# A change to a kernel

A Trainium2 kernel in Tile for eight cores. Each change is traced through the code before it is run; then its result is given, and at the end why.

## The inputs

From the reference program:

~~~python
kernel_name = 'mk_audio_tower_d1_tok_audfeat2048_r4_64c16b'
~~~

The reference program's inputs, by name, type and shape, before any split over the cores:

~~~text
x: bfloat16 [64, 96, 512]
L0_attn_Wq: bfloat16 [2048, 512]
L0_attn_Wk: bfloat16 [512, 512]
L0_attn_Wv: bfloat16 [512, 512]
L0_attn_Wo: bfloat16 [512, 2048]
L0_attn_qn_w: bfloat16 [128]
L0_attn_kn_w: bfloat16 [128]
L0_ffn_w1: bfloat16 [1408, 512]
L0_ffn_w2: bfloat16 [1408, 512]
L0_ffn_w3: bfloat16 [512, 1408]
~~~

## The kernel

This version passes the check below. Lines that stand in the diff are not repeated here, as marked.

~~~python
import numpy as np
import concourse.tile as tile
from concourse import mybir
F32 = mybir.dt.float32
BF = mybir.dt.bfloat16
F16 = mybir.dt.float16
I32 = mybir.dt.int32
AF = mybir.ActivationFunctionType
OP = mybir.AluOpType
AX = mybir.AxisListType
GRP = [list(range(8))]
R8 = ("core_a", "core_b", "hbm")
def input_shard_spec():
    return {
        "x": (R8, None, None),
        "L0_attn_Wq": (R8, None),
        "L0_attn_Wk": (("core_a", "core_b"), "hbm"),
        "L0_attn_Wv": (R8, None),
        "L0_attn_Wo": (None, R8),
        "L0_ffn_w1": ("hbm", ("core_a", "core_b")),
# ... lines 21 to 43 stand in the diff
    ident_d = nc.inline_tensor(ident_np.astype(bf), name="identc")
    mk = np.zeros((32, 640), np.float32)
    for t in range(32):
        mk[t, t:128:32] = 1.0
        for r in range(16):
            mk[t, 128 + 32 * r + t + 1 : 128 + 32 * r + 32] = -3.0e38
    mask_d = nc.inline_tensor(mk.astype(bf), name="maskc")
    bo = np.zeros((128, 4), np.float32)
    for b in range(4):
        bo[32 * b : 32 * b + 32, b] = 1.0
    bo_d = nc.inline_tensor(bo.astype(bf), name="blkones")
    x = ins["x"]
    out = outs[0]
    from contextlib import ExitStack
    with ExitStack() as es:
        cp = es.enter_context(tc.sbuf_pool(name="cp", bufs=1))
        wk = es.enter_context(tc.sbuf_pool(name="wk", bufs=2))
        psS = es.enter_context(tc.psum_pool(name="psS", bufs=2))
        psG = es.enter_context(tc.psum_pool(name="psG", bufs=2))
        def bigps(name, dt=F32, n=512):
            return psS.tile([128, 2, n], dt, name=name, tag="S")
        def psA(shape, name, dt=F32):
            return psG.tile(shape, dt, name=name, tag="GA")
        def psB(shape, name, dt=F32):
            return psG.tile(shape, dt, name=name, tag="GB")
        PS = (psA, psB)
# ... lines 70 to 80 stand in the diff
        nc.vector.memset(onesf[:], 1.0)
        om = cp.tile([128, 128], BF, name="om")
        nc.vector.memset(om[:], 1.0 / 512)
        nhalf = cp.tile([128, 16], F32, name="nhalf")
        nc.vector.memset(nhalf[:], -0.5)
        vT = cp.tile([128, 4, 8, 33], BF, name="vT")
        nc.vector.memset(vT[:, :, :, 32:33], 1.0)
        pg = cp.tile([128, 4], F32, name="pg")
# ... lines 89 to 100 stand in the diff
            nc.sync.dma_start(out=xt[32 * i : 32 * i + 32, g], in_=x[b].rearrange("(w c) t -> c w t", w=3))
        for b in range(8):
            ldx(b)
        nc.scalar.dma_start(out=wqn[:], in_=ins["L0_attn_Wq"].rearrange("(a p) f -> p a f", p=128))
# ... lines 105 to 112 stand in the diff
        I = ident[:, 0, :]
# ... lines 114 to 131 stand in the diff
                shared_outs=[eA[:], eG[:], eO[:], eF[0][:], eF[1][:], e3[:], *[t[:] for r in ey for t in r]],
                sems=10,
            )
        )
        S = cc.sems
# ... lines 137 to 148 stand in the diff
            for d in range(4):
# ... lines 150 to 285 stand in the diff
            rc = wk.tile([128, 4, 1], F32, name="rcs", bufs=1)
            nc.vector.reciprocal(rc[:], po[:, :, 32:33])
            nc.vector.tensor_tensor(hT[g][:, :, 32 * i : 32 * i + 32], po[:, :, 0:32], rc[:].to_broadcast([128, 4, 32]), OP.mult)
        def layernorm(g, src, y):
            ps = PS[g]
            pm = ps([128, 128], "pm")
            for d in range(4):
                nc.tensor.matmul(pm[:], om[:], src[:, d, :], start=(d == 0), stop=(d == 3))
            xc = wk.tile([128, 4, 128], BF, name="xc")
# ... lines 295 to 316 stand in the diff
                        if hb < 4:
                            hd = 4 * hb + j
                            w = eA[:, hd // 2, d * 256 + (hd % 2) * 128 : d * 256 + (hd % 2) * 128 + 128]
# ... lines 320 to 394 stand in the diff
                ctx = wk.tile([128, 16, 4, 32], F16, name="ctx1", tag="pT")
            for b in range(4):
                pc = ps([128, 16, 32], "pc")
                sl = slice(32 * b, 32 * b + 32)
                for gg in range(4):
                    nc.tensor.matmul(pc[:, 4 * gg : 4 * gg + 4, :], v[sl, gg, :], pTa[sl, gg, :], start=True, stop=True)
                if b % 2 == 0:
# ... lines 402 to 418 stand in the diff
                p = bigps("pf")
                for w in range(2):
                    wv = eF[w][:].rearrange("p (d h) f -> p d (h f)", d=4)
# ... lines 422 to 473 stand in the diff
~~~

## The check

Each version is built for the chip and then run in the instruction-level simulator with its race detector on. The run must end, and the outputs must be finite and agree with the reference within bounds. A version can fail by a data race, a semaphore race, a deadlock, NaN or inf, wrong values, a read of memory that it has not written, or a refusal by the build. The simulator fills memory that was never written with NaN and refuses most reads of bytes that still belong to an earlier tile. Tile gives a tile its slot at its first write; tiles of one tag take their slots in the order in which the code first writes them, while other ready work may be reordered; a deadlock over slots is found when the kernel is built.

## Change 1, to the kernel above

~~~diff
--- before.py
+++ after.py
@@ -21,23 +21,19 @@
         "L0_ffn_w2": ("hbm", ("core_a", "core_b")),
         "L0_ffn_w3": (R8, None),
     }
-def _rope_mats():
+def _rope_tab():
     inv = 1.0 / 10000.0 ** (np.arange(0, 128, 2, dtype=np.float32) / 128)
-    m = np.zeros((128, 32, 128), np.float32)
-    i = np.arange(64)
-    for t in range(32):
-        f = (np.float32(t) * inv).astype(np.float32)
-        c, s = np.cos(f), np.sin(f)
-        m[i, t, i] = c
-        m[i + 64, t, i + 64] = c
-        m[i + 64, t, i] = -s
-        m[i, t, i + 64] = s
+    f = (np.arange(32, dtype=np.float32)[None, :] * inv[:, None]).astype(np.float32)
+    c, s = np.cos(f), np.sin(f)
+    m = np.zeros((128, 32, 2), np.float32)
+    m[0:64, :, 0], m[0:64, :, 1] = c, s
+    m[64:128, :, 0], m[64:128, :, 1] = -s, c
     return m
 def kernel(tc, ins, outs):
     import ml_dtypes
     nc = tc.nc
     bf = ml_dtypes.bfloat16
-    rope_d = nc.inline_tensor(_rope_mats().reshape(128, 4096).astype(np.float16), name="ropec")
+    rope_d = nc.inline_tensor(_rope_tab().reshape(128, 64).astype(np.float16), name="ropec")
     ident_np = np.zeros((128, 256), np.float32)
     ident_np[:, 0:128] = np.eye(128)
     ident_np[:, 128:256] = 2 * np.eye(128)
@@ -70,11 +66,13 @@
         wu = cp.tile([128, 1], F32, name="wu")
         nc.vector.memset(wu[:], 0.0)
         wu2 = cp.tile([128, 1], F32, name="wu2")
-        nc.scalar.activation(wu2[:], wu[:], AF.Exp)
         ident = cp.tile([128, 2, 128], BF, name="ident")
         mask = cp.tile([32, 640], BF, name="mask")
         bones = cp.tile([128, 4], BF, name="bones")
-        sx = wk.tile([128, 2, 2, 512], BF, name="sx", tag="rope", bufs=1)
+        rtab = cp.tile([128, 32, 2], F16, name="rtab")
+        rdiag = cp.tile([128, 64], F16, name="rdiag")
+        rope = cp.tile([128, 32, 2, 64], F16, name="rope")
+        ropev = rope[:].rearrange("p t a f -> p t (a f)")
         ones = cp.tile([128, 128], BF, name="ones")
         nc.vector.memset(ones[:], 1.0)
         onesf = cp.tile([128, 128], F32, name="onesf")
@@ -89,12 +87,11 @@
         nc.vector.memset(pg[:], 0.0)
         xt = cp.tile([128, 2, 3, 512], BF, name="xt")
         xq, xk, xv = xt[:, :, 0, :], xt[:, :, 1, :], xt[:, :, 2, :]
-        wqn = cp.tile([128, 2, 512], BF, name="wqn")
+        wqn = cp.tile([128, 2, 512], BF, name="wqn", tag="wq")
         wkn = cp.tile([128, 256], BF, name="wkn")
         wvn = cp.tile([64, 512], BF, name="wvn")
         w12n = cp.tile([88, 2, 8, 128], BF, name="w12n")
-        w3n = cp.tile([64, 1408], BF, name="w3n")
-        won = cp.tile([128, 4, 256], BF, name="won")
+        won = cp.tile([128, 4, 256], BF, name="won", tag="wo")
         nw = cp.tile([128, 2], BF, name="nw")
         def ldx(b):
             g, i = divmod(b, 4)
@@ -105,8 +102,10 @@
         nc.scalar.dma_start(out=ident[:], in_=ident_d[:, :].rearrange("p (a f) -> p a f", a=2))
         nc.scalar.dma_start(out=wkn[:], in_=ins["L0_attn_Wk"][:, :])
         nc.scalar.dma_start(out=wvn[:], in_=ins["L0_attn_Wv"][:, :])
+        nc.scalar.activation(wu2[:], wu[:], AF.Exp)
+        nc.sync.dma_start(out=bones[:], in_=bo_d[:, :])
         nc.sync.dma_start(out=won[:], in_=ins["L0_attn_Wo"].rearrange("(a p) f -> p a f", p=128))
-        nc.sync.dma_start(out=bones[:], in_=bo_d[:, :])
+        nc.sync.dma_start(out=rtab[:], in_=rope_d[:, :].rearrange("p (t a) -> p t a", a=2))
         nc.sync.dma_start(out=nw[:, 0:1], in_=ins["L0_attn_qn_w"].rearrange("(p o) -> p o", o=1))
         nc.sync.dma_start(out=nw[:, 1:2], in_=ins["L0_attn_kn_w"].rearrange("(p o) -> p o", o=1))
         nc.sync.dma_start(out=mask[:], in_=mask_d[:, :])
@@ -114,18 +113,19 @@
         I2 = ident[:, 1, :]
         Ih = cp.tile([128, 128], F16, name="Ih")
         nw1 = cp.tile([128, 2], F32, name="nw1")
-        mA = cp.tile([128, 1536], BF, name="mA")
+        mA = cp.tile([128, 1536], BF, name="mA", tag="mA")
         eA = cp.tile([128, 8, 1536], BF, name="eA")
         mG = cp.tile([128, 4], F32, name="mG")
         eG = cp.tile([128, 8, 4], F32, name="eG")
         mO = cp.tile([128, 2, 512], BF, name="mO")
         eO = cp.tile([128, 8, 2, 512], BF, name="eO")
-        mF = [cp.tile([128, 704], BF, name=f"mF{w}") for w in range(2)]
+        mF1 = cp.tile([128, 704], BF, name="mF1")
         eF = [cp.tile([128, 8, 704], BF, name=f"eF{w}") for w in range(2)]
-        m3 = cp.tile([128, 11, 64], BF, name="m3")
         e3 = cp.tile([128, 8, 11, 64], BF, name="e3")
         my = [[cp.tile([128, 256], BF, name=f"my{g}{h}") for h in range(2)] for g in range(2)]
         ey = [[cp.tile([128, 8, 256], BF, name=f"ey{g}{h}") for h in range(2)] for g in range(2)]
+        gam = cp.tile([128, 4], F32, name="gam")
+        thr = cp.tile([128, 2, 4], F32, name="thr")
         cc = es.enter_context(
             tc.collective(
                 replica_groups=GRP,
@@ -137,12 +137,25 @@
         def bcast(e, m, sem, pat):
             inc = cc.remote_dma_broadcast_einops(e[:], m[:], remote_sem=sem, repeat=pat)
             cc.wait_inc(sem, inc, acquire=[e[:]])
-        def qkv_prep():
+        SC = float(1.0 / np.sqrt(32.0))
+        hT = [cp.tile([128, 4, 128], BF, name=f"hT{g}") for g in range(2)]
+        y1 = [cp.tile([128, 4, 128], F16, name=f"y1{g}") for g in range(2)]
+        vv = [cp.tile([128, 4, 128], F16, name=f"v{g}") for g in range(2)]
+        uq = [cp.tile([128, 80, 32], BF, name="uqA"), None]
+        sq = [cp.tile([128, 80, 32], BF, name="sqA"), None]
+        h2 = [cp.tile([128, 4, 128], BF, name=f"h2{g}") for g in range(2)]
+        y2 = [cp.tile([128, 4, 128], F16, name=f"y2{g}") for g in range(2)]
+        def warm(n):
+            pw = psA([128, 512], "pw")
+            for _ in range(n):
+                nc.tensor.matmul(pw[:, 0:256], om[:], onesf[:].bitcast(BF), start=True, stop=True)
+        def q_prep():
             pt = psB([128, 4, 256], "ptq", BF)
             for d in range(4):
                 for a in range(2):
                     nc.tensor.transpose(pt[:, d, a * 128 : (a + 1) * 128], wqn[:, a, d * 128 : (d + 1) * 128], I)
             nc.vector.tensor_copy(mA[:, 0:1024], pt[:].rearrange("p d f -> p (d f)"))
+        def kv_prep():
             pt = psB([128, 512], "ptk", BF)
             for d in range(2):
                 nc.tensor.transpose(pt[:, d * 128 : (d + 1) * 128], wkn[:, d * 128 : (d + 1) * 128], I)
@@ -150,136 +163,102 @@
                 nc.tensor.transpose(pt[:, 256 + d * 64 : 256 + (d + 1) * 64], wvn[:, d * 128 : (d + 1) * 128], I[0:64, 0:64])
             nc.vector.tensor_copy(mA[:, 1024:1536], pt[:])
             bcast(eA, mA, S[0], "R p f -> S p R f")
-        def late_loads():
+            w3n = cp.tile([64, 1408], BF, name="w3n", tag="wq")
             nc.vector.memset(w12n[0:1, 0, 0, 0:1], 0.0)
             nc.vector.memset(w12n[0:1, 1, 0, 0:1], 0.0)
             nc.vector.memset(w3n[0:1, 0:1], 0.0)
             nc.sync.dma_start(out=w12n[:, 0], in_=ins["L0_ffn_w1"].rearrange("(a p) f -> p a f", p=88))
             nc.sync.dma_start(out=w12n[:, 1], in_=ins["L0_ffn_w2"].rearrange("(a p) f -> p a f", p=88))
             nc.sync.dma_start(out=w3n[:], in_=ins["L0_ffn_w3"][:, :])
-        def rope_load():
-            r = wk.tile([128, 32, 128], F16, name="rope", tag="rope", bufs=1)
-            nc.sync.dma_start(out=r[:], in_=rope_d[:, :].rearrange("p (a f) -> p a f", a=32))
-            return r
-        def gamma_sums():
-            for w in range(2):
-                ab = wk.tile([88, 1024], BF, name="ab", tag="qt", bufs=1)
-                nc.scalar.activation(ab[:], w12n[:, w].rearrange("p a f -> p (a f)"), AF.Abs, accum_out=pg[0:88, w : w + 1])
-            ab = wk.tile([64, 1408], BF, name="ab3", tag="qt", bufs=1)
-            nc.scalar.activation(ab[:], w3n[:], AF.Abs, accum_out=pg[0:64, 2:3])
-            pgt = psB([128, 4], "pgt")
-            nc.tensor.matmul(pgt[:], onesf[:], pg[:], start=True, stop=True)
-            nc.vector.tensor_copy(mG[:], pgt[:])
-            bcast(eG, mG, S[1], "R p f -> S p R f")
+            return w3n
+        def rope_build():
+            nc.vector.tensor_tensor(rdiag[:], ident[:, 0, 0:64], ident[:, 0, 64:128], OP.add)
+            for c in range(4):
+                sl = slice(8 * c, 8 * c + 8)
+                nc.gpsimd.tensor_tensor(
+                    rope[:, sl],
+                    rdiag[:].unsqueeze(1).unsqueeze(1).to_broadcast([128, 8, 2, 64]),
+                    rtab[:, sl].unsqueeze(3).to_broadcast([128, 8, 2, 64]),
+                    OP.mult,
+                )
         def wo_prep():
             pt = psB([128, 2, 512], "pto", BF)
             for i in range(2):
                 for a in range(4):
                     nc.tensor.transpose(pt[:, i, a * 128 : (a + 1) * 128], won[:, a, i * 128 : (i + 1) * 128], I)
             nc.vector.tensor_copy(mO[:], pt[:])
-            bcast(eO, mO, S[2], "R p d f -> S p R d f")
-        def ffn_prep():
-            gam = cp.tile([128, 4], F32, name="gam")
-            nc.vector.tensor_reduce(gam[:], eG[:].rearrange("p r f -> p f r"), AX.X, OP.add)
-            thr = cp.tile([128, 2, 4], F32, name="thr")
-            n = 1.0 / (1408 * 512)
-            nc.vector.tensor_scalar(thr[:, 0, :], gam[:], 0.5 * n, 0.5e-8, OP.mult, OP.add)
-            nc.vector.tensor_scalar(thr[:, 1, :], gam[:], -0.5 * n, -0.5e-8, OP.mult, OP.add)
-            for w in range(2):
-                t = wk.tile([88, 8, 128], BF, name="qt", tag="qt", bufs=1)
-                nc.vector.tensor_scalar(t[:], w12n[:, w], thr[0:88, 0, w : w + 1], None, OP.is_gt)
-                nc.vector.tensor_scalar(w12n[:, w], w12n[:, w], thr[0:88, 1, w : w + 1], None, OP.is_lt)
-                nc.vector.tensor_tensor(t[:], w12n[:, w], t[:], OP.subtract)
-                pt = bigps(f"ptw{w}", BF, 352)
-                ptv = pt[:].rearrange("p a f -> p (a f)")
-                for a in range(8):
-                    nc.tensor.transpose(ptv[:, a * 88 : (a + 1) * 88], t[:, a, :], I[0:88, 0:88])
-                nc.vector.tensor_copy(mF[w][:], ptv)
-                bcast(eF[w], mF[w], S[3 + w], "R p f -> S p R f")
-            q3 = wk.tile([64, 1408], BF, name="q3", tag="qt", bufs=1)
-            nc.vector.tensor_scalar(q3[:], w3n[:], thr[0:64, 0, 2:3], None, OP.is_gt)
-            nc.vector.tensor_scalar(w3n[:], w3n[:], thr[0:64, 1, 2:3], None, OP.is_lt)
-            nc.vector.tensor_tensor(q3[:], w3n[:], q3[:], OP.subtract)
-            pt = bigps("ptw3", BF, 352)
-            ptv = pt[:].rearrange("p a f -> p (a f)").rearrange("p (a f) -> p a f", f=64)
-            for a in range(11):
-                nc.tensor.transpose(ptv[:, a, :], q3[:, a * 128 : (a + 1) * 128], I[0:64, 0:64])
-            nc.vector.tensor_copy(m3[:], ptv)
-            bcast(e3, m3, S[5], "R p a f -> S p R a f")
         def vtrans(g):
             pt = psB([128, 4, 128], f"ptv{g}", BF)
             for sb in range(4):
                 nc.tensor.transpose(pt[:, sb, :], xv[:, g, sb * 128 : (sb + 1) * 128], I)
             nc.vector.tensor_copy(vT[:, :, 4 * g : 4 * g + 4, 0:32], pt[:].rearrange("p s (b c) -> p s b c", b=4))
-        SC = float(1.0 / np.sqrt(32.0))
-        hT = [cp.tile([128, 4, 128], BF, name=f"hT{g}") for g in range(2)]
-        y1 = [cp.tile([128, 4, 128], F16, name=f"y1{g}") for g in range(2)]
-        uq = [None, None]
-        sq = [None, None]
-        vv = [cp.tile([128, 4, 128], F16, name=f"v{g}") for g in range(2)]
-        uq[0] = cp.tile([128, 80, 32], BF, name="uqA")
-        sq[0] = cp.tile([128, 80, 32], BF, name="sqA")
+        mb = cp.tile([128, 4], BF, name="mb")
+        fl = cp.tile([1, 1], I32, name="fl")
         def bound():
+            pn = psA([128, 2, 2, 16], "pn")
             for g in range(2):
-                nc.gpsimd.tensor_tensor(sx[:, g], xt[:, g, 0:2, :], xt[:, g, 0:2, :], OP.mult)
-            pn = psA([128, 2, 2, 4, 4], "pn")
+                sx = wk.tile([128, 2, 512], BF, name="sx", tag="qt", bufs=2)
+                nc.vector.tensor_tensor(sx[:], xt[:, g, 0:2, :], xt[:, g, 0:2, :], OP.mult)
+                for w in range(2):
+                    for tb in range(4):
+                        nc.tensor.matmul(pn[:, g, w, 4 * tb : 4 * tb + 4], sx[:, w, tb * 128 : (tb + 1) * 128], bones[:], start=True, stop=True)
+                nc.vector.tensor_reduce(mb[:, 2 * g : 2 * g + 2], pn[:, g], AX.X, OP.max)
+                yield
+            pm = psA([1, 2, 2, 128], "pmb")
             for g in range(2):
                 for w in range(2):
-                    for tb in range(4):
-                        nc.tensor.matmul(pn[:, w, g, tb, :], sx[:, g, w, tb * 128 : (tb + 1) * 128], bones[:], start=True, stop=True)
-            mb = cp.tile([128, 2], BF, name="mb")
-            nc.vector.tensor_reduce(mb[:], pn[:].rearrange("p w g t b -> p w (g t b)"), AX.X, OP.max)
-            pm = psA([1, 2, 128], "pmb")
-            for w in range(2):
-                nc.tensor.matmul(pm[:, w, :], mb[:, w : w + 1], I, start=True, stop=True)
+                    nc.tensor.matmul(pm[:, w, g, :], mb[:, 2 * g + w : 2 * g + w + 1], I, start=True, stop=True)
             m2 = cp.tile([1, 2], F32, name="m2")
-            nc.vector.tensor_reduce(m2[:], pm[:], AX.X, OP.max)
+            nc.vector.tensor_reduce(m2[:], pm[:].rearrange("p w g f -> p w (g f)"), AX.X, OP.max)
             m3_ = cp.tile([1, 1], F32, name="m3_")
             nc.vector.tensor_tensor(m3_[:], m2[:, 0:1], m2[:, 1:2], OP.mult)
-            fl = cp.tile([1, 1], I32, name="fl")
             nc.vector.tensor_scalar(fl[:], m3_[:], 50000.0, None, OP.is_le)
-            return fl
-        def tok(pr):
+            yield
+        pTs, pos = {}, {}
+        def s_tile(n):
+            pr, sb = divmod(n, 4)
             g, i0 = divmod(2 * pr, 4)
-            pT = wk.tile([128, 4, 2, 512], BF, name="pT")
-            for sb in range(4):
-                p = bigps("s2")
-                for j in range(2):
-                    sl = slice(32 * (i0 + j), 32 * (i0 + j) + 32)
-                    nc.tensor.matmul(p[:, j, :], xk[sl, g, sb * 128 : (sb + 1) * 128], xq[sl, g, :], start=True, stop=True)
-                nc.scalar.activation(pT[:, sb], p[:], AF.Exp, scale=SC)
-            po = psB([128, 2, 4, 33], "po")
+            if sb == 0:
+                pTs[pr] = wk.tile([128, 4, 2, 512], BF, name="pT")
+            p = bigps("s2")
+            for j in range(2):
+                sl = slice(32 * (i0 + j), 32 * (i0 + j) + 32)
+                nc.tensor.matmul(p[:, j, :], xk[sl, g, sb * 128 : (sb + 1) * 128], xq[sl, g, :], start=True, stop=True)
+            nc.scalar.activation(pTs[pr][:, sb], p[:], AF.Exp, scale=SC)
+        def pv(n):
+            pr, sb = divmod(n, 4)
+            g, i0 = divmod(2 * pr, 4)
+            if sb == 0:
+                pos[pr] = psB([128, 2, 4, 33], "po")
+            po, pT = pos[pr], pTs[pr]
             for j in range(2):
                 for tb in range(4):
-                    for sb in range(4):
-                        nc.tensor.matmul(po[:, j, tb, :], pT[:, sb, j, tb * 128 : (tb + 1) * 128], vT[:, sb, 2 * pr + j, :], start=(sb == 0), stop=(sb == 3))
-            rc = wk.tile([128, 2, 4, 1], F32, name="rc")
-            nc.vector.reciprocal(rc[:], po[:, :, :, 32:33])
-            for j in range(2):
-                i = i0 + j
-                nc.vector.tensor_tensor(hT[g][:, :, 32 * i : 32 * i + 32], po[:, j, :, 0:32], rc[:, j].to_broadcast([128, 4, 32]), OP.mult)
+                    first = sb == 0 and j == 0 and tb == 0
+                    nc.tensor.matmul(po[:, j, tb, :], pT[:, sb, j, tb * 128 : (tb + 1) * 128], vT[:, sb, 2 * pr + j, :], start=first, stop=(sb == 3), skip_group_check=True)
+            if sb == 3:
+                rc = wk.tile([128, 2, 4, 1], F32, name="rc")
+                nc.vector.reciprocal(rc[:], po[:, :, :, 32:33])
+                for j in range(2):
+                    i = i0 + j
+                    nc.vector.tensor_tensor(hT[g][:, :, 32 * i : 32 * i + 32], po[:, j, :, 0:32], rc[:, j].to_broadcast([128, 4, 32]), OP.mult)
         def tok_slow(b):
             g, i = divmod(b, 4)
             qs, ks = xq[32 * i : 32 * i + 32, g, :], xk[32 * i : 32 * i + 32, g, :]
             mx = wk.tile([128, 4], F32, name="mx", bufs=1)
-            for h in range(2):
-                p = bigps("s1")
-                for j in range(2):
-                    tb = 2 * h + j
-                    nc.tensor.matmul(p[:, j, :], qs[:, tb * 128 : (tb + 1) * 128], ks, start=True, stop=True)
-                nc.vector.tensor_reduce(mx[:, 2 * h : 2 * h + 2], p[:], AX.X, OP.max, negate=True)
+            for tb in range(4):
+                p = psA([128, 512], "s1")
+                nc.tensor.matmul(p[:], qs[:, tb * 128 : (tb + 1) * 128], ks, start=True, stop=True)
+                nc.vector.tensor_reduce(mx[:, tb : tb + 1], p[:], AX.X, OP.max, negate=True)
             dg = wk.tile([128, 4, 128], BF, name="dg", bufs=1)
             for tb in range(4):
                 nc.vector.tensor_scalar(dg[:, tb, :], I, mx[:, tb : tb + 1], None, OP.mult)
-            pT = wk.tile([128, 4, 512], BF, name="pTs", tag="pT")
-            for h in range(2):
-                p = bigps("s2")
-                for j in range(2):
-                    sb = 2 * h + j
-                    nc.tensor.matmul(p[:, j, :], ks[:, sb * 128 : (sb + 1) * 128], qs, start=True, stop=False)
-                    nc.tensor.matmul(p[:, j, :], ones[:], dg[:].rearrange("p a f -> p (a f)"), start=False, stop=True)
-                nc.scalar.activation(pT[:, 2 * h : 2 * h + 2, :], p[:], AF.Exp, scale=SC)
-            po = psB([128, 4, 33], "po")
+            pT = wk.tile([128, 4, 512], BF, name="pTs", tag="ctx", bufs=1)
+            for sb in range(4):
+                p = psA([128, 512], "s3")
+                nc.tensor.matmul(p[:], ks[:, sb * 128 : (sb + 1) * 128], qs, start=True, stop=False)
+                nc.tensor.matmul(p[:], ones[:], dg[:].rearrange("p a f -> p (a f)"), start=False, stop=True)
+                nc.scalar.activation(pT[:, sb, :], p[:], AF.Exp, scale=SC)
+            po = psB([128, 4, 33], "pos")
             for tb in range(4):
                 for sb in range(4):
                     nc.tensor.matmul(po[:, tb, :], pT[:, sb, tb * 128 : (tb + 1) * 128], vT[:, sb, b, :], start=(sb == 0), stop=(sb == 3))
@@ -295,22 +274,56 @@
             nc.vector.tensor_tensor(xc[:], src[:], pm[:].unsqueeze(1).to_broadcast([128, 4, 128]), OP.subtract)
             s2 = wk.tile([128, 4, 128], BF, name="s2q")
             nc.vector.tensor_tensor(s2[:], xc[:], xc[:], OP.mult)
-            pv = ps([128, 1], "pv")
+            yield
+            pv_ = ps([128, 1], "pv")
             for d in range(4):
-                nc.tensor.matmul(pv[:], s2[:, d, :], om[:, 0:1], start=(d == 0), stop=(d == 3))
+                nc.tensor.matmul(pv_[:], s2[:, d, :], om[:, 0:1], start=(d == 0), stop=(d == 3))
             va = wk.tile([128, 1], F32, name="va")
-            nc.vector.tensor_scalar(va[:], pv[:], 1e-5, None, OP.add)
+            nc.vector.tensor_scalar(va[:], pv_[:], 1e-5, None, OP.add)
             rs = wk.tile([128, 1], F32, name="rs")
             nc.gpsimd.tensor_tensor(rs[:], va[:], nhalf[:, 0:1], OP.pow)
+            yield
             dg = wk.tile([128, 128], BF, name="dgl")
             nc.vector.tensor_scalar(dg[:], I, rs[:], None, OP.mult)
             pb = ps([128, 128], "pbl")
             nc.tensor.matmul(pb[:], ones[:], dg[:], start=True, stop=True)
             nc.vector.tensor_tensor(y[:], xc[:], pb[:].unsqueeze(1).to_broadcast([128, 4, 128]), OP.mult)
+            yield
+        krs, rqs = {}, {}
         def qkv(g):
             ps = PS[g]
             y = y1[g]
-            for hb in [4, 0, 1, 2, 3]:
+            if g == 1:
+                uq[1] = wk.tile([128, 80, 32], BF, name="uqB", tag="pT")
+                sq[1] = wk.tile([128, 80, 32], BF, name="sqB", tag="pT")
+            u, s2 = uq[g], sq[g]
+            st = {}
+            def kchain(n):
+                if n == 0:
+                    pss = bigps("pssk")
+                    for kg in range(4):
+                        nc.tensor.matmul(pss[:, 1, kg : kg + 1], s2[:, 64 + 4 * kg : 68 + 4 * kg, :], ones[:, 0:1], start=True, stop=True)
+                    for t in range(32):
+                        nc.tensor.matmul(pss[:, 0, t * 16 : t * 16 + 16], ropev[:, t, :], u[:, 64:80, t], start=True, stop=True)
+                    ss = wk.tile([128, 4], F32, name="ssk")
+                    nc.vector.tensor_scalar(ss[:], pss[:, 1, 0:4], 1.0 / 128, 1e-6, OP.mult, OP.add)
+                    rk = wk.tile([128, 4], F32, name="rk")
+                    nc.gpsimd.tensor_tensor(rk[:], ss[:], nhalf[:, 0:4], OP.pow)
+                    st["kr0"] = wk.tile([128, 16, 32], F16, name="kr0", bufs=1)
+                    nc.scalar.copy(st["kr0"][:], pss[:, 0, :].rearrange("p (t h) -> p h t", h=16))
+                    st["rk"] = rk
+                elif n == 1:
+                    dk = wk.tile([128, 4, 128], F16, name="dk", bufs=1)
+                    for kg in range(4):
+                        nc.vector.tensor_scalar(dk[:, kg, :], I, st["rk"][:, kg : kg + 1], None, OP.mult)
+                    st["dk"] = dk
+                else:
+                    prk = bigps("prk")
+                    nc.tensor.matmul(prk[:, 0, :], ones[:], st["dk"][:].rearrange("p a f -> p (a f)"), start=True, stop=True)
+                    kr = wk.tile([128, 16, 32], F16, name="kr")
+                    nc.vector.tensor_tensor(kr[:].rearrange("p h t -> p (h t)"), st["kr0"][:].rearrange("p h t -> p (h t)"), prk[:, 0, :], OP.mult)
+                    krs[g] = kr
+            for n, hb in enumerate([4, 0, 1, 2, 3]):
                 p = ps([128, 4, 128], "pq")
                 for j in range(4):
                     for d in range(4):
@@ -320,75 +333,75 @@
                         else:
                             w = eA[:, 2 * j + d // 2, 1024 + (d % 2) * 128 : 1152 + (d % 2) * 128]
                         nc.tensor.matmul(p[:, j, :], w, y[:, d, :], start=(d == 0), stop=(d == 3))
+                    if j == 1:
+                        yield
                 c = 0 if hb < 4 else 1
                 src = p[:].rearrange("p h (b t) -> p h b t", b=4)
                 pat = "p (b h) t -> p h b t" if hb < 4 else "p (h b) t -> p h b t"
                 sl = slice(16 * hb, 16 * hb + 16)
-                nc.vector.tensor_scalar(uq[g][:, sl, :].rearrange(pat, b=4), src, nw1[:, c : c + 1], None, OP.mult)
-                nc.scalar.activation(sq[g][:, sl, :].rearrange(pat, b=4), src, AF.Square)
+                if g == 1 and n % 2 == 1:
+                    nc.scalar.activation(u[:, sl, :].rearrange(pat, b=4), src, AF.Copy, scale=nw1[:, c : c + 1])
+                else:
+                    nc.vector.tensor_scalar(u[:, sl, :].rearrange(pat, b=4), src, nw1[:, c : c + 1], None, OP.mult)
+                nc.scalar.activation(s2[:, sl, :].rearrange(pat, b=4), src, AF.Square)
+                if 1 <= n <= 3:
+                    kchain(n - 1)
+                yield
             pvv = ps([128, 512], "pvv")
             for d in range(4):
                 nc.tensor.matmul(pvv[:], y[:, d, :], eA[:, :, 1280 + d * 64 : 1344 + d * 64], start=(d == 0), stop=(d == 3))
             nc.scalar.copy(vv[g][:].rearrange("p g d -> p (g d)"), pvv[:])
-        def attn_a(g):
+            yield
+        def attn(g):
             ps = PS[g]
-            u, s2 = uq[g], sq[g]
-            pss = ps([128, 20], "pss")
-            for kg in range(4):
-                nc.tensor.matmul(pss[:, kg : kg + 1], s2[:, 64 + 4 * kg : 68 + 4 * kg, :], ones[:, 0:1], start=True, stop=True)
+            u, s2, v = uq[g], sq[g], vv[g]
+            pss = ps([128, 16], "pss")
             for k in range(16):
-                nc.tensor.matmul(pss[:, 4 + k : 5 + k], s2[:, 4 * k : 4 * k + 4, :], ones[:, 0:1], start=True, stop=True)
-            ss = wk.tile([128, 20], F32, name="ss")
-            nc.vector.tensor_scalar(ss[:, 0:4], pss[:, 0:4], 1.0 / 128, 1e-6, OP.mult, OP.add)
-            nc.vector.tensor_scalar(ss[:, 4:20], pss[:, 4:20], 128e-6, None, OP.add)
-            rk = wk.tile([128, 4], F32, name="rk")
-            nc.gpsimd.tensor_tensor(rk[:], ss[:, 0:4], nhalf[:, 0:4], OP.pow)
+                nc.tensor.matmul(pss[:, k : k + 1], s2[:, 4 * k : 4 * k + 4, :], ones[:, 0:1], start=True, stop=True)
+            ss = wk.tile([128, 16], F32, name="ss")
+            nc.vector.tensor_scalar(ss[:], pss[:], 128e-6, None, OP.add)
             rq = wk.tile([128, 16, 1], F32, name="rq")
-            nc.gpsimd.tensor_tensor(rq[:].rearrange("p a o -> p (a o)"), ss[:, 4:20], nhalf[:], OP.pow)
-            pkr = ps([128, 32, 16], "pkr")
-            for t in range(32):
-                nc.tensor.matmul(pkr[:, t, :], rope[:, t, :], u[:, 64:80, t], start=True, stop=True)
-            kr0 = wk.tile([128, 16, 32], F16, name="kr0", bufs=1)
-            nc.scalar.copy(kr0[:], pkr[:].rearrange("p t h -> p h t"))
-            dk = wk.tile([128, 4, 128], F16, name="dk", bufs=1)
-            for kg in range(4):
-                nc.vector.tensor_scalar(dk[:, kg, :], I, rk[:, kg : kg + 1], None, OP.mult)
-            prk = ps([128, 512], "prk")
-            nc.tensor.matmul(prk[:], ones[:], dk[:].rearrange("p a f -> p (a f)"), start=True, stop=True)
-            kr = wk.tile([128, 16, 32], F16, name="kr")
-            nc.vector.tensor_tensor(kr[:].rearrange("p h t -> p (h t)"), kr0[:].rearrange("p h t -> p (h t)"), prk[:], OP.mult)
+            nc.gpsimd.tensor_tensor(rq[:].rearrange("p a o -> p (a o)"), ss[:], nhalf[:], OP.pow)
+            yield
             qr = wk.tile([128, 64, 32], F16, name="qr")
             for tb in range(4):
                 p = ps([128, 8, 64], "pqr")
                 for t in range(8):
-                    nc.tensor.matmul(p[:, t, :], rope[:, tb * 8 + t, :], u[:, 0:64, tb * 8 + t], start=True, stop=True)
-                nc.scalar.copy(qr[:, :, tb * 8 : tb * 8 + 8], p[:].rearrange("p t h -> p h t"))
+                    nc.tensor.matmul(p[:, t, :], ropev[:, tb * 8 + t, :], u[:, 0:64, tb * 8 + t], start=True, stop=True)
+                if tb % 2:
+                    nc.vector.tensor_copy(qr[:, :, tb * 8 : tb * 8 + 8], p[:].rearrange("p t h -> p h t"))
+                else:
+                    nc.scalar.copy(qr[:, :, tb * 8 : tb * 8 + 8], p[:].rearrange("p t h -> p h t"))
+                if tb % 2:
+                    yield
+            kr = krs[g]
             psc = ps([128, 16, 32], "psc")
             nc.tensor.matmul(psc[:].rearrange("p a s -> p (a s)"), mask[:, 0:128], mask[:, 128:640], start=True, stop=False)
             for k in range(16):
                 nc.tensor.matmul(psc[:, k, :], qr[:, 4 * k : 4 * k + 4, :], kr[:, k, :], start=False, stop=(k == 15))
-            return psc, rq
-        def attn_b(g, psc, rq):
-            ps = PS[g]
-            v = vv[g]
             mx = wk.tile([128, 16, 1], F32, name="mxa")
             nc.vector.tensor_reduce(mx[:].rearrange("p a o -> p (a o)"), psc[:], AX.X, OP.max)
             sc = wk.tile([128, 16, 32], F32, name="sc", bufs=1)
             nc.vector.tensor_tensor(sc[:], psc[:], mx[:].to_broadcast([128, 16, 32]), OP.subtract)
+            yield
             nc.vector.tensor_tensor(sc[:], sc[:], rq[:].to_broadcast([128, 16, 32]), OP.mult)
-            nc.scalar.activation(sc[:], sc[:], AF.Exp)
+            ex = wk.tile([128, 16, 32], F16, name="ex")
+            nc.scalar.activation(ex[:], sc[:], AF.Exp)
+            yield
             sm = wk.tile([128, 16, 1], F32, name="sm")
-            nc.vector.tensor_reduce(sm[:].rearrange("p a o -> p (a o)"), sc[:], AX.X, OP.add)
+            nc.vector.tensor_reduce(sm[:].rearrange("p a o -> p (a o)"), ex[:], AX.X, OP.add)
             rc = wk.tile([128, 16, 1], F32, name="rca")
             nc.vector.reciprocal(rc[:], sm[:])
             pb = wk.tile([128, 16, 32], F16, name="pb")
-            nc.vector.tensor_tensor(pb[:], sc[:], rc[:].to_broadcast([128, 16, 32]), OP.mult)
+            nc.vector.tensor_tensor(pb[:], ex[:], rc[:].to_broadcast([128, 16, 32]), OP.mult)
+            yield
             ppt = ps([128, 4, 128], "ppt", F16)
             pbv = pb[:].rearrange("p (g b) s -> p g (b s)", g=4)
             for gg in range(4):
                 nc.tensor.transpose(ppt[:, gg, :], pbv[:, gg, :], Ih[:])
             pTa = wk.tile([128, 4, 128], F16, name="pTa")
             nc.vector.tensor_copy(pTa[:], ppt[:])
+            yield
             if g == 0:
                 ctx = wk.tile([128, 16, 4, 32], F16, name="ctx", bufs=1)
             else:
@@ -402,17 +415,18 @@
                     nc.vector.tensor_copy(ctx[:, :, b, :], pc[:])
                 else:
                     nc.scalar.copy(ctx[:, :, b, :], pc[:])
+                if b % 2:
+                    yield
             po = ps([128, 4, 128], "pwo")
             cv = ctx[:].rearrange("p h b t -> p h (b t)")
             for D in range(4):
                 for hd in range(16):
                     nc.tensor.matmul(po[:, D, :], eO[:, hd // 2, hd % 2, D * 128 : (D + 1) * 128], cv[:, hd, :], start=(hd == 0), stop=(hd == 15))
-            h2 = wk.tile([128, 4, 128], BF, name="h2")
-            nc.vector.tensor_tensor(h2[:], po[:], hT[g][:], OP.add)
-            y2 = wk.tile([128, 4, 128], F16, name="y2")
-            layernorm(g, h2, y2)
-            return h2, y2
-        def ffn(g, h2, y2):
+                if D < 3:
+                    yield
+            nc.vector.tensor_tensor(h2[g][:], po[:], hT[g][:], OP.add)
+            yield
+        def ffn(g):
             hid = wk.tile([128, 12, 128], F16, name="hid")
             for ab in range(3):
                 na = min(4, 11 - 4 * ab)
@@ -422,52 +436,142 @@
                     for j in range(na):
                         a = 4 * ab + j
                         for d in range(4):
-                            nc.tensor.matmul(p[:, w, j * 128 : (j + 1) * 128], wv[:, d, 128 * a : 128 * a + 128], y2[:, d, :], start=(d == 0), stop=(d == 3))
-                th = wk.tile([128, 512], F32, name="th", bufs=1)
+                            nc.tensor.matmul(p[:, w, j * 128 : (j + 1) * 128], wv[:, d, 128 * a : 128 * a + 128], y2[g][:, d, :], start=(d == 0), stop=(d == 3))
+                    if w == 0:
+                        yield
+                th = wk.tile([128, 512], F16, name="th", bufs=1)
                 nc.scalar.activation(th[:, 0 : na * 128], p[:, 0, 0 : na * 128], AF.Tanh, scale=-0.5)
                 nc.vector.scalar_tensor_tensor(hid[:, 4 * ab : 4 * ab + na].rearrange("p a f -> p (a f)"), th[:, 0 : na * 128], 1.0, p[:, 1, 0 : na * 128], OP.add, OP.mult)
+                yield
             for h in range(2):
                 p = PS[g]([128, 256], "py")
                 for d in range(2):
-                    nc.tensor.matmul(p[:, d * 128 : (d + 1) * 128], h2[:, 2 * h + d, :], I2, start=(d == 0), stop=False, skip_group_check=True)
+                    nc.tensor.matmul(p[:, d * 128 : (d + 1) * 128], h2[g][:, 2 * h + d, :], I2, start=(d == 0), stop=False, skip_group_check=True)
                 for a in range(11):
                     nc.tensor.matmul(p[:], hid[:, a, :], e3[:, 4 * h : 4 * h + 4, a, :], start=False, stop=(a == 10), skip_group_check=True)
                 nc.scalar.mul(my[g][h][:], p[:], 0.5)
                 bcast(ey[g][h], my[g][h], S[6 + 2 * g + h], "R p f -> S p R f")
                 ov = out.rearrange("(r g b) t (h d) -> g h (b t) r d", r=8, g=2, h=2)[g, h]
                 nc.sync.dma_start(out=ov, in_=ey[g][h][:])
-        qkv_prep()
+                yield
+        def gather_ffn():
+            ab = wk.tile([88, 1024], BF, name="ab", tag="qt", bufs=2)
+            nc.scalar.activation(ab[:], w12n[:, 0].rearrange("p a f -> p (a f)"), AF.Abs, accum_out=pg[0:88, 0:1])
+            nc.vector.tensor_reduce(pg[0:88, 1:2], w12n[:, 1].rearrange("p a f -> p (a f)"), AX.X, OP.add, apply_absolute_value=True)
+            ab = wk.tile([64, 1408], BF, name="ab3", tag="qt", bufs=2)
+            nc.scalar.activation(ab[:], w3n[:], AF.Abs, accum_out=pg[0:64, 2:3])
+            yield
+            pgt = bigps("pgt")
+            nc.tensor.matmul(pgt[:, 0, 0:4], onesf[:], pg[:], start=True, stop=True)
+            nc.vector.tensor_copy(mG[:], pgt[:, 0, 0:4])
+            bcast(eG, mG, S[1], "R p f -> S p R f")
+            bcast(eO, mO, S[2], "R p d f -> S p R d f")
+            yield
+            nc.vector.tensor_reduce(gam[:], eG[:].rearrange("p r f -> p f r"), AX.X, OP.add)
+            n = 1.0 / (1408 * 512)
+            nc.vector.tensor_scalar(thr[:, 0, :], gam[:], 0.5 * n, 0.5e-8, OP.mult, OP.add)
+            nc.vector.tensor_scalar(thr[:, 1, :], gam[:], -0.5 * n, -0.5e-8, OP.mult, OP.add)
+            yield
+            for w in range(2):
+                t = wk.tile([88, 8, 128], BF, name="qt", tag="qt", bufs=2)
+                nc.vector.tensor_scalar(t[:], w12n[:, w], thr[0:88, 0, w : w + 1], None, OP.is_gt)
+                nc.vector.tensor_scalar(w12n[:, w], w12n[:, w], thr[0:88, 1, w : w + 1], None, OP.is_lt)
+                nc.vector.tensor_tensor(t[:], w12n[:, w], t[:], OP.subtract)
+                yield
+                pt = bigps(f"ptw{w}", BF, 352)
+                ptv = pt[:].rearrange("p a f -> p (a f)")
+                for a in range(8):
+                    nc.tensor.transpose(ptv[:, a * 88 : (a + 1) * 88], t[:, a, :], I[0:88, 0:88])
+                mF = mF1 if w else cp.tile([128, 704], BF, name="mF0", tag="mA")
+                nc.vector.tensor_copy(mF[:], ptv)
+                bcast(eF[w], mF, S[3 + w], "R p f -> S p R f")
+                yield
+            q3 = wk.tile([64, 1408], BF, name="q3", tag="qt", bufs=2)
+            nc.vector.tensor_scalar(q3[:], w3n[:], thr[0:64, 0, 2:3], None, OP.is_gt)
+            nc.vector.tensor_scalar(w3n[:], w3n[:], thr[0:64, 1, 2:3], None, OP.is_lt)
+            nc.vector.tensor_tensor(q3[:], w3n[:], q3[:], OP.subtract)
+            yield
+            pt = bigps("ptw3", BF, 352)
+            ptv = pt[:].rearrange("p a f -> p (a f)").rearrange("p (a f) -> p a f", f=64)
+            for a in range(11):
+                nc.tensor.transpose(ptv[:, a, :], q3[:, a * 128 : (a + 1) * 128], I[0:64, 0:64])
+            m3 = cp.tile([128, 11, 64], BF, name="m3", tag="wo")
+            nc.vector.tensor_copy(m3[:], ptv)
+            bcast(e3, m3, S[5], "R p a f -> S p R a f")
+            yield
+        E = mybir.EngineType
+        es.enter_context(tc.manual_schedule(engines={E.PE, E.Activation, E.DVE, E.Pool, E.SP}))
+        B0 = bound()
+        LN = [layernorm(g, hT[g], y1[g]) for g in range(2)]
+        LM = [layernorm(g, h2[g], y2[g]) for g in range(2)]
+        Q = [qkv(g) for g in range(2)]
+        G = gather_ffn()
+        st = {"b": B0, "l": LN[0], "L": LN[1], "m": LM[0], "M": LM[1], "q": Q[0], "Q": Q[1], "g": G}
+        st["a"], st["A"], st["f"], st["F"] = attn(0), attn(1), ffn(0), ffn(1)
+        def go(order):
+            for c in order:
+                if c != " ":
+                    next(st[c], None)
+        s_tile(0)
+        s_tile(1)
+        q_prep()
+        s_tile(2)
+        w3n = kv_prep()
         vtrans(0)
-        tok(0)
-        late_loads()
+        pv(0)
+        s_tile(3)
+        go("b")
+        pv(1)
+        s_tile(4)
         nc.vector.tensor_copy(Ih[:], I)
         nc.vector.tensor_scalar(nw1[:], nw[:], 1.0, None, OP.add)
+        rope_build()
+        go("b")
+        pv(2)
+        s_tile(5)
+        go("b")
+        pv(3)
+        s_tile(6)
         wo_prep()
-        fl = bound()
-        rope = rope_load()
-        tok(1)
-        layernorm(0, hT[0], y1[0])
+        pv(4)
+        s_tile(7)
         vtrans(1)
-        tok(2)
-        qkv(0)
-        tok(3)
-        layernorm(1, hT[1], y1[1])
-        tc.mark_branch_hint_location("unsafe", "LikelyTaken")
+        pv(5)
+        s_tile(8)
+        pv(6)
+        s_tile(9)
+        pv(7)
         safe = nc.values_load(fl[0:1, 0:1], min_val=0, max_val=1)
-        with tc.If(safe == 0, label="unsafe"):
-            for b in range(8):
+        with tc.If(safe == 0):
+            for b in range(4):
                 tok_slow(b)
-            for g in range(2):
-                layernorm(g, hT[g], y1[g])
-            qkv(0)
-        gamma_sums()
-        a0 = attn_a(0)
-        uq[1] = wk.tile([128, 80, 32], BF, name="uqB", tag="pT")
-        sq[1] = wk.tile([128, 80, 32], BF, name="sqB", tag="pT")
-        qkv(1)
-        ffn_prep()
-        h0 = attn_b(0, *a0)
-        a1 = attn_a(1)
-        ffn(0, *h0)
-        h1 = attn_b(1, *a1)
-        ffn(1, *h1)
+        go("l")
+        s_tile(10)
+        pv(8)
+        go("l")
+        s_tile(11)
+        pv(9)
+        go("l")
+        s_tile(12)
+        pv(10)
+        go("q")
+        s_tile(13)
+        pv(11)
+        go("q")
+        s_tile(14)
+        pv(12)
+        go("q")
+        s_tile(15)
+        pv(13)
+        go("q")
+        pv(14)
+        pv(15)
+        with tc.If(safe == 0):
+            for b in range(4, 8):
+                tok_slow(b)
+        go("g q L q g q L q L q q q a")
+        go("Q a Q a g Q a Q g a Q a g Q a Q g a Q g a Q a g Q a g Q a a a a")
+        go("A m A m A m A A f A f A f A f A f A f A A A A A f M f M M F F F F F F F F")
+        for c in st:
+            for _ in st[c]:
+                print("left", c)
~~~

### Trace

1. Hunks in order.
   - `_rope_tab` shrinks the constant to [128, 64].
   - `rtab`, `rdiag` and `rope` join `cp`, and the `rope` tag of `wk` goes.
   - `wqn`/`w3n` share tag `wq`, `won`/`m3` share `wo`, and `mA`/`mF0` share `mA`.
   - DMA order shifts and the Exp warm-up moves.
   - `gam`, `thr`, `h2`, `y2`, `uqA` and `sqA` move in `cp`.
   - `rope_build` runs on Pool.
   - `bound` is split by yields, and `sx` takes tag `qt` with 2 slots.
   - `tok` becomes `s_tile`/`pv` with one `start`.
   - `tok_slow` moves to GA/GB banks and tag `ctx`.
   - `layernorm`, `qkv`, `attn`, `ffn` and `gather_ffn` become generators.
   - `manual_schedule` and strings of letters set the order, with two `tc.If` blocks.

2. Are the rope values the same? `rdiag[p,f]` is `ident[p,f] + ident[p,f+64]`, which is 1 where p mod 64 = f. `rope[p,t,a,f] = rdiag[p,f]*rtab[p,t,a]`. For p = 5: a = 0 gives column 5 = c, and a = 1 gives column 69 = s. For p = 69: column 5 = -s, column 69 = c. The old matrix had exactly `m[i,t,i]=c`, `m[i,t,i+64]=s`, `m[i+64,t,i]=-s`, `m[i+64,t,i+64]=c`. The four Pool slices 0-7, 8-15, 16-23 and 24-31 fill all 32 t. Operands are SBUF only, as the Trainium skill's PSUM page demands of GpSimd.

3. Does one `start` per `po` lose sums? `po` is 2·4·33·4 = 1056 bytes, one bank. The first matmul (sb=0, j=0, tb=0) clears the whole bank for its quadrants, M = 128 covering all four. The other seven groups at sb=0 have `start=False` on clear bits, so they overwrite; sb=1..3 add. The PSUM page allows exactly this for disjoint columns. PE keeps matmul order. Between pv(0) and pv(3) no other matmul targets that bank, since other GB tiles take the other slot.

4. PSUM space and slots. S: 2 slots × 2 banks = 4; GA 2; GB 2; total 8. `pn` stays open over three `b` steps, and only `pmb` joins it in GA. GB sees ptq, ptk, ptv0, po0, pto, po1, ptv1, po2, po3: po1 opens after `wo_prep` and only ptv1 is opened beside it, so two slots suffice. `layernorm` 0 and `qkv(0)` use GA while po2 and po3 use GB. Later `Q` uses GB, `a` uses GA, and `g` and `kchain` use S, each S tile of theirs finishing inside a step. `ffn` holds one S tile across a yield when no other S user is running. `pwo` is held across yields while its tag's other slot is free. No allocation needs a release that stands later in the code.

5. Tag `pT`, two slots: pT0, pT1, pT2 at s_tile(8) after pv(3), pT3 at s_tile(12) after pv(7), which precedes it, then `uqB` after pv(11) and `sqB` after pv(15). `ctx1` comes after the pqr matmuls of `attn(1)`, the last reads of `uqB`. `pTs` in `tok_slow` uses tag `ctx`: 4·512·2 = 4096 bytes, equal to `ctx`, all uses before it.

6. Do generators reach each read late enough? `layernorm` yields 3 times: `l` is called 3 times before the first `q`, and hT[0] is complete at pv(7). `L` starts after pv(15) and runs 3 times before the first `Q`. `qkv` yields 2·5+1 = 11: four `q` in single calls plus seven in the first long string, so vv[0] is written before attention needs it. `Q` counts 11. `attn` yields 1+2+1+1+1+1+2+3+1 = 13; `a` gets at least that many before `m`. `A` likewise finishes before the first `M`. `gather_ffn` yields 9: two `g` then seven. `f` and `F` yield 6+2 = 8. `m` completes y2[0] before the first `f`. Every producer stands ahead of its reader.

7. Does `kchain` read early? At n = 1 (hb 0) it reads u[:, 64:80] and s2[:, 64:80], written at n = 0 by hb = 4. `pssk` puts the 32×16 rotated keys in bank 0 and four norms in bank 1; only those columns are read. `kr` has two slots for g = 0 and 1; `kr0` and `dk`, one slot each, are consumed in step n = 2 of their own group.

8. `w3n` in slot `wq`: its memset on DVE follows both `wqn` readers in `q_prep`; 2816 bytes is the larger. `m3` (1408) follows `wo_prep`, the last reader of `won`. `mF0` over `mA`: the broadcast of `mA` reads it by remote DMA. Can `mF0` be written while that send is open? `wait_inc` acquires only `eA`, but the send names `m[:]` as an operand, so Tile's release of `mA` depends on that accessor. The write also follows `thr`, which needs `eG` from every core. Nothing printed contradicts that order; the internals of the send are not printed.

9. `bound`: `mb[:, 2g+w]` receives the max over 16 of `pn[:, g, w]`; `pmb` [1,2,2,128] F32 is 2048 bytes, one bank; `m2` reduces over g and lane. The third `b` writes `fl` before `values_load`. The first If redoes batches 0-3 after pv(7) and before `l`; the second redoes 4-7 after pv(15) and before `L`. Both halves of hT are corrected ahead of use.

10. New operands. `AF.Copy` takes `scale=nw1[:, c:c+1]`, a [128,1] pointer; the ScalarE page allows such a scale. `apply_absolute_value=True` on `tensor_reduce` replaces the Abs sum; the Trainium skill does not say. `pg` rows beyond 88 or 64 were zeroed. `ex` in F16 holds values at most 1 and `sm` adds in F32; `th` in F16 lies in [-1,1]. These roundings are near those already taken by `pb` and `hid`.

11. Space per partition: `rtab`+`rdiag` +256; separate `w3n` -2816 with `wq` +768; `qt` second slot +2816; `mF0` and `m3` -2816; `ex` +2048; `th` -1024. The sum is -768. `rope` moves 8192 from `wk` to `cp`, and `h2`/`y2` move 4096 likewise. No growth apart from tiny tiles.

12. Cross-core waits: each broadcast issues its send before its wait, and every core takes the same order S0, S1, S2, S3, S4, S5, then S6-S9. No send stands behind a wait that it alone could satisfy.

13. Weighing: the counts, slots and accumulation flags all close. The riskiest new access is the write of `mF0` over `mA`, closed by the send's operand `m[:]` in `bcast` and the dependence through `eG`. The remaining doubt is how the manual schedule treats the two If blocks and the send. The forecast is a pass.

Verdict before the run: it passes the check (chance of passing: 77 in 100).

### Result

The version passed the check.

## Why change 1 passed

A near version deadlocked:

~~~text
concourse.bass_interp.DeadlockException: Deadlock detected!
Tile s1_849 (needed by I-847, BassTileConditionalBlock from kernel.py::570) is waiting for a slot of tag 'GA' of pool 'psG' (bufs=2); only 1 of that tag's slots is held (by pq_826), but this control-flow block can't start until as many are free as its body uses.
If the tiles on a line above must be live at the same time, raise bufs= for their tag or give some of them another tag.
Core 0, ins I-1069, InstActivation from kernel.py::459 deadlocked waiting for instruction I-847, BassTileConditionalBlock from kernel.py::570 to start in instruction I-1069
[cut]
~~~

From that version to this one:

~~~diff
--- before.py
+++ after.py
@@ -566,5 +566,4 @@
         go("q")
         pv(14)
-        go("q")
         pv(15)
         with tc.If(safe == 0):
~~~

The order could most easily have broken at the second `with tc.If(safe == 0):`. Its body, `tok_slow`, draws `s1` and `s3` from tag `GA`, which has two slots. `qkv(0)` uses the same tag for `pq`, and its `if j == 1:` / `yield` pauses with a `pq` half filled.

In this version four `go("q")` calls stand before that block. They stop at n=0 middle, n=0 end, n=1 middle and n=1 end, so no `pq` is open. `pv(15)` also ends the last `po`.

The near version has a fifth `go("q")` between `pv(14)` and `pv(15)`. It stops in the middle of n=2, and its `pq` is freed only by reads that `manual_schedule` puts after the block. The message supplies the rule: the control-flow block "can't start until as many are free as its body uses". It names `pq_826` as the holder and `s1_849` as the waiter. "only 1 of that tag's slots is held" therefore still blocks, because the body needs two. Removing that one call leaves an even count.

The first If stands before any `go("l")` or `go("q")`; `pmb` has been read by then, so `GA` is empty.

The trace in hindsight. The forecast was right, but the decisive place was not tested. Step 4 walked the `GA` slots and claimed "No allocation needs a release that stands later in the code" without looking at the slots the If bodies need. The claim is true here only because four `q` calls end on a whole hb. Step 13 left the If blocks as a doubt, which the pass settles.

False: step 4, "`pn` stays open over three `b` steps": its last read is the `mb` reduce of the second, and `pmb` opens in the third. Step 8, "both `wqn` readers": `q_prep` issues eight transposes. Incomplete: the `GB` list of step 4 leaves out `pos`, which both If bodies draw from that tag. Step 7 changes its index: its "step n = 2" is the argument of `kchain`, and that call runs at n = 3 of the loop over `hb`.

Step 8 rested on unprinted internals of the send. The simulator run reported no race there; the chip was not run. The yield counts of step 6 (3, 11, 13, 9 and 8) and the sum of -768 recount correctly.

To carry over. When generators pause with a pool tile open under a manual schedule, count the calls before each `tc.If` and check that as many slots of every tag as the tiles first written in its body use are free there, since holding one of two can already deadlock the build.
